# A change to a kernel

A Trainium2 kernel in raw Bass. Each change is traced through the code before it is run; then its result is given, and at the end why.

## The inputs

The reference program's inputs, by name, type and shape:

~~~text
x: float32 [8, 256, 256]
itok_B_6_14: int32 [8]
condB_dt: float32 [8]
L0_cond_ln_g: float32 [256]
L0_cond_ln_b: float32 [256]
L0_cond_subj_emb: float32 [32, 64]
L0_cond_hyp_w1: float32 [64, 128]
L0_cond_hyp_b1: float32 [128]
L0_cond_hyp_w2: float32 [128, 128]
L0_cond_hyp_b2: float32 [128]
L0_cond_sty_w1: float32 [128, 64]
L0_cond_sty_b1: float32 [64]
L0_cond_sty_w2: float32 [64, 512]
L0_cond_sty_b2: float32 [512]
L0_cond_router_w: float32 [256, 8]
L0_cond_exp_w1: float32 [8, 256, 1024]
L0_cond_exp_b1: float32 [8, 1024]
L0_cond_exp_w2: float32 [8, 1024, 256]
L0_cond_exp_b2: float32 [8, 256]
L1_cond_A_grid: float32 [2, 256, 256]
L1_cond_B_grid: float32 [3, 256, 256]
~~~

## The kernel

This version passes the check below. Parts that the changes do not touch are left out, as marked.

~~~python
from contextlib import ExitStack
import numpy as np
import concourse.bass as bass
from concourse import mybir
ALU = mybir.AluOpType
ACT = mybir.ActivationFunctionType
F32 = mybir.dt.float32
F32R = mybir.dt.float32r
BF16 = mybir.dt.bfloat16
F16 = mybir.dt.float16
I32 = mybir.dt.int32
AX_X = mybir.AxisListType.X
P = 128
NB, T, D = 8, 256, 256
N = NB * T
NJ = N // P
KD = D // P
E, FF, TOPK = 8, 1024, 2
S_SUB, SE, SH = 32, 64, 128
FB = FF // P
ST = 256
TB = ST // P
ROWS = N * TOPK // P
NC = ROWS + E - 1
# ... lines 25 to 37 stand in the diff
C_NEXT = C_EDGE + 24
C_ALL = C_NEXT + KD * P
def width(s):
# ... lines 41 to 46 stand in the diff
def turn_bank(s):
    return 5 if s == 1 else 4
def cols_of_parity(s):
    return sum(width(n) for n in range(s % 2, s + 1, 2))
def stencil(n):
    d1, d2 = np.zeros((n, n)), np.zeros((n, n))
# ... lines 53 to 60 left out
def constants():
    c = np.zeros((P, C_ALL), np.float32)
    p = np.arange(P)
    c[:, C_IDENT:C_IDENT + P] = np.eye(P)
    c[:, C_BEFORE:C_BEFORE + P] = p[:, None] < p[None, :]
    c[:, C_LATER:C_LATER + NJ * E] = np.tile(np.arange(E) > 0, NJ)
    lead = np.array([first_col(s) for s in range(NS)])
# ... lines 68 to 74 stand in the diff
        for n, m in enumerate((0.5 * d2, d1)):
            c[2 * q + n, C_NEXT + P * q + row % P] = m[row, other]
    c[:, C_D1:C_D1 + KD * T] = d1.T.reshape(KD, P, T).transpose(1, 0, 2).reshape(P, -1)
    c[:, C_D2:C_D2 + KD * T] = 0.5 * d2.T.reshape(KD, P, T).transpose(1, 0, 2).reshape(P, -1)
    for n, (m, w, own) in enumerate(((d2, 0.5, 1.0), (d1, -1.0, 0.0), (d1, 1.0, 0.0))):
# ... lines 80 to 92 left out
def pack(inputs):
    out = np.zeros((P, SMALL_ALL + B1_ALL), np.float32)
    b1 = np.asarray(inputs["L0_cond_exp_b1"])
    out[:, SMALL_ALL:] = b1.reshape(E, FB, P).transpose(2, 0, 1).reshape(P, B1_ALL)
    for name, (rows, cols, at) in SMALL.items():
        a = np.asarray(inputs["L0_cond_" + name])
        if name == "router_w":
            a = a.reshape(KD, P, E).transpose(1, 0, 2)
        elif a.ndim == 1 and cols > 1:
            a = a.reshape(cols, P).T
        out[:rows, at:at + cols] = a.reshape(rows, cols)
# ... lines 104 to 110 stand in the diff
            return ctx.enter_context(nc.sbuf_tensor(name, shape, dt_))
        def sem(name):
            return ctx.enter_context(nc.semaphore(name))
        psum = ctx.enter_context(nc.psum_tensor("psum", [P, 8, 512], F32))
        banks = [psum[:, i, :] for i in range(8)]
        x_sb = sb("x_sb", [P, NJ, D])
        cst = sb("cst", [P, C_ALL])
        ident = cst[:, C_IDENT:C_IDENT + P]
# ... lines 119 to 125 stand in the diff
        b1_all = sb("b1_all", [P, E, FB])
        grid = sb("grid", [P, 5, KD, D])
        gr = sb("gr", [P, 3, KD * D])
        dt_b = sb("dt_b", [P, NB])
        dt_n = sb("dt_n", [P, NB])
        edge_w = sb("edge_w", [P, 2, 2 * KD, 8])
        edge_t = sb("edge_t", [P, KD, 8])
        with ExitStack() as phase:
            def own(name, shape, dt_=F32):
                return phase.enter_context(nc.sbuf_tensor(name, shape, dt_))
# ... lines 136 to 139 left out
            relu = own("relu", [P, BANKS, 2, ST])
            slot_h = own("slot_h", [P, 2, 2, KD, ST], F32R)
# ... lines 142 to 149 stand in the diff
            def own(name, shape, dt_=F32):
                return phase.enter_context(nc.sbuf_tensor(name, shape, dt_))
            h_pre = own("h_pre", [P, KD, N])
            hT = own("hT", [P, KD, N])
            own("w_split_first", [P, 10240])
            z = own("z", [P, 4, D])
            tok = own("tok", [P, NC, TOPK * NJ], F16)
            own("w_split_last", [P, 6144 - 1024 - TOPK * NJ * NC // 2])
# ... lines 158 to 214 left out
            low_f = own("low_f", [P, TOPK * NJ], F16)
            col_f = own("col_f", [P, TOPK * NJ], F16)
            row_of = own("row_of", [P, P, TOPK * NJ], F16)
            col_of = own("col_of", [P, NC, TOPK * NJ], F16)
            token_of = own("token_of", [P, TOPK * NJ], F16)
            e_cmp = own("e_cmp", [NS, 2, E])
            e_sum = own("e_sum", [NS, 1])
            own("gathered_part", [P, 2 * NS * E + NS - 2 * E - 1])
            second = own("second", [P, NC])
# ... lines 224 to 229 stand in the diff
        rw_sb = part("router_w").rearrange("p (k e) -> p k e", k=KD)
        emb, hw1, hw2, sw1, sw2 = (part(n) for n in ("subj_emb", "hyp_w1", "hyp_w2", "sty_w1", "sty_w2"))
        hb1, hb2, sbi1, sbi2 = (part(n) for n in ("hyp_b1", "hyp_b2", "sty_b1", "sty_b2"))
        ln_gain, ln_offset = part("ln_g"), part("ln_b")
# ... lines 234 to 241 stand in the diff
            NEXT = [own(f"t_next_{par}", [P, 2 * D]) for par in range(2)]
            FD = [psum[:, 4 + 2 * par:6 + 2 * par, :].rearrange("p b n -> p (b n)") for par in range(2)]
            SUM = [psum[:, 2 * par:2 * par + 2, :].rearrange("p q (i d) -> p i q d", i=2) for par in range(2)]
            edge_p = own("edge_p", [P, 2, 2, 4, 2, 4])
        x_in = [sem(f"x_in{i}") for i in range(4)]
# ... lines 247 to 278 left out
        first_sent = sem("first_sent")
# ... lines 280 to 285 left out
        l1_done, relu_ok, hid_hi, hid_lo, l2_done = (sem("l1_done"), sem("relu_ok"), sem("hid_hi"),
                                                     sem("hid_lo"), sem("l2_done"))
        pool_go = sem("pool_go")
        part_ok = sem("part_ok")
        tr_done, y_ok = sem("tr_done"), sem("y_ok")
        y_left = sem("y_left")
        l2_half, y_half = sem("l2_half"), sem("y_half")
# ... lines 293 to 325 stand in the diff
            return k if m is None else TURNS * m + (k - TURNS)
        def landed(k, m):
            return 16 * (k // 2 + 1) if m is None else 8 * TURNS * m + 16 * (k // 2 + 1) - 8 * TURNS
        def moved(k, m):
            per = 16 * cols_of_parity(TURNS - 1)
            return 16 * cols_of_parity(k) if m is None else per * m + 16 * cols_of_parity(k) - per
        def single(k, m):
            return k // 3 if m is None else TURNS // 3 * m + k // 3 - TURNS // 3
# ... lines 334 to 337 left out
        CHUNK = 8
# ... lines 339 to 345 left out
        def _(sp):
            for i in range(4):
                sp.dma_start(x_sb[:, 4 * i:4 * i + 4, :], x_tok[:, 4 * i:4 * i + 4, :]).then_inc(x_in[i], 16)
                if i == 0:
                    sp.dma_start(small_sb[:, :], small[:, 0:SMALL_ALL]).then_inc(sty_in, 16)
            def load(dst, src, s):
                sp.dma_start(dst, src).then_inc(s, 16)
# ... lines 353 to 358 left out
            for b in range(NB):
                sp.wait_ge(*rows_taken(b))
# ... lines 361 to 363 left out
            def load_w1(k, m):
                s, par = at_slot(k, m), k % 2
                e = sp.value_load(e_idx[0:1, bass.DynSlice(s, 1)], min_val=0, max_val=E - 1)
                sp.wait_ge(w1_hi, s - 1)
                sp.wait_ge(w1_lo, s - 1)
                sp.dma_start(w1_raw[par].rearrange("p (k f) -> p k f", k=KD),
                             w1_of[:, bass.DynSlice(e, 1), :, :].rearrange("p e k f -> p (e k) f")
                             ).then_inc(w1_in[par], 16)
            def load_w2(k, m):
                s, par = at_slot(k, m), k % 2
                e = sp.value_load(e_idx[0:1, bass.DynSlice(s, 1)], min_val=0, max_val=E - 1)
                sp.wait_ge(w2_hi, s - 1)
                sp.wait_ge(w2_lo, s - 1)
# ... lines 377 to 382 stand in the diff
            for s in range(2):
                sp.dma_start(w1_raw[s].rearrange("p (k f) -> p k f", k=KD),
                             w1_of[:, bass.DynSlice(first_e[s], 1), :, :].rearrange("p e k f -> p (e k) f")
                             ).then_inc(w1_in[s], 16)
            sp.wait_ge(rows_in[0], moved(0, None))
            for s in range(2):
                sp.dma_start(w2_raw[s].rearrange("p (b d) -> p b d", b=FB),
                             w2_of[:, bass.DynSlice(first_e[s], 1), :, :].rearrange("p e b d -> p (e b) d")
# ... lines 391 to 395 left out
            with sp.Fori(1, ROUNDS + 1) as m:
                for k in range(FIRST - 1, FIRST - 1 + TURNS):
                    load_w1(k + 1, m)
                    load_w2(k, m)
            for k in range(NS - 2, NS):
                if k < NS - 1:
                    load_w1(k + 1, None)
                load_w2(k, None)
            sp.wait_ge(l2_done, NS)
# ... lines 405 to 417 stand in the diff
                    sp.wait_ge(t_mm, g - 1)
                else:
                    sp.wait_ge(next_clear, par + 1)
                for n, (u, ready) in enumerate(((U2, t_u2), (U1, t_u1))):
                    sp.wait_ge(ready, g + 1)
                    for q, row in ((0, 0), (1, P - 1)):
                        sp.dma_start(NEXT[par][2 * q + n:2 * q + n + 1, :].rearrange("p (i d) -> p i d", i=2),
# ... lines 425 to 427 left out
            for g in range(LAST):
                if g + 1 < LAST:
                    rows_next(g + 1)
                sp.wait_ge(t_relu, g + 1)
                sp.dma_start(out_tok[:, 4 * g:4 * g + 4, :],
                             OUT[g % 2].rearrange("p (j d) -> p j d", j=4)).then_inc(out_dma[g % 2], 16)
            for q in range(2):
                sp.wait_ge(t_relu, NPAIR + q)
                sp.dma_start(out_tok[:, 4 * LAST + q:4 * LAST + 4:2, :],
                             OUT[LAST % 2].rearrange("p (i q d) -> p q i d", i=2, q=2)[:, q]).then_inc(out_dma[2], 16)
            sp.wait_ge(out_dma[0], 16 * (NPAIR // 2))
# ... lines 439 to 444 stand in the diff
                act.dma_start(dst, src).then_inc(s, 16)
            load(id_i[:, :], ids.rearrange("(a b) -> a b", a=1).partition_broadcast(S_SUB), sty_in)
# ... lines 447 to 452 stand in the diff
                act.wait_ge(sty_pe, i + 1)
                if i == 0:
                    last = act.activation(se_t[:, :], banks[1][0:SE, 0:NB], ACT.Copy)
                elif i == 1:
                    last = act.activation(hy1[:, :], banks[1][:, 8:8 + NB], ACT.Relu, bias=hb1[:, 0:1])
                elif i == 2:
                    last = act.activation(hy2[:, :], banks[1][:, 16:16 + NB], ACT.Identity, bias=hb2[:, 0:1])
                elif i == 3:
                    last = act.activation(sy1[:, :], banks[1][0:SH // 2, 24:24 + NB], ACT.Relu, bias=sbi1[:, 0:1])
                else:
                    for c in range(4):
                        last = act.activation(sty[:, c, :], banks[1][:, 32 + 8 * c:40 + 8 * c], ACT.Identity,
                                              bias=sbi2[:, c:c + 1])
# ... lines 466 to 472 left out
            def styled(b):
                act.wait_ge(aff_ok, b + 1)
                for k in range(KD):
                    last = act.activation(hT[:, k, T * b:T * b + T], h_pre[:, k, T * b:T * b + T], ACT.Identity,
                                          bias=aff_b[:, b, k:k + 1], scale=aff_a[:, b, k:k + 1])
                last.then_inc(ht_ok, 1)
            def rows(b):
                at = rows_bank(b)
                act.wait_ge(back_t, b + 1)
                act.activation(h_tok[:, 2 * b:2 * b + 2, 0:KD * P + E], psum[:, at:at + 2, 0:KD * P + E],
                               ACT.Copy).then_inc(htok_act, 1)
# ... lines 484 to 493 left out
            act.activation(gexp[:, :, :], gabs[:, :, :], ACT.Exp, scale=-1.0).then_inc(sty_act, 1)
            act.wait_ge(sty_act, 7)
            act.activation(gln[:, :, :], gexp[:, :, :], ACT.Ln, bias=ones8[:, 0:1]).then_inc(sty_act, 1)
# ... lines 497 to 506 left out
                styled(b)
            for b in BY_SCALAR[1:]:
# ... lines 509 to 514 stand in the diff
                if not first:
                    act.wait_ge(l1_done, BANKS * (s - 1))
                act.activation(w_split[:, 0, par, 0, :], w1_raw[par], ACT.Copy).then_inc(w1_hi, 1)
            def split_w2(k, m):
                s, par = at_slot(k, m), k % 2
                act.wait_ge(w2_in[par], landed(k, m))
                if k >= 2:
                    act.wait_ge(l2_done, s - 1)
                act.activation(w_split[:, 1, par, 0, :], w2_raw[par], ACT.Copy).then_inc(w2_hi, 1)
            def split_h(k, m):
# ... lines 525 to 528 left out
                act.activation(slot_h[:, par, 0, :, 0:n],
                               banks[turn_bank(k)].rearrange("p (k n) -> p k n", k=KD)[:, :, 0:n],
                               ACT.Copy).then_inc(h_hi, 1)
            def relus(k, m, bank):
# ... lines 533 to 536 left out
                for i in range(2):
                    blk = 2 * bank + i
                    bias = b1_cur[:, par, blk:blk + 1]
# ... lines 540 to 545 left out
                last.then_inc(part_ok if width(k) == 1 else relu_ok, 1)
            def high(k, m, bank):
                s, par, n = at_slot(k, m), k % 2, P * width(k)
                act.wait_ge(relu_ok, BANKS * s + bank + 1)
                if k >= 2 and bank == 0:
                    act.wait_ge(l2_done, s - 1)
                act.activation(hid[:, par, 0, 2 * bank:2 * bank + 2, 0:n], relu[:, bank, :, 0:n],
                               ACT.Relu if width(k) == 1 else ACT.Copy).then_inc(hid_hi, 1)
            def step(k, m, last_slot=False):
                s, par = at_slot(k, m), k % 2
                e = act.value_load(e_idx[0:1, bass.DynSlice(s, 1)], min_val=0, max_val=E - 1)
                act.activation(b1_cur[:, par, :],
                               b1_all[:, bass.DynSlice(e, 1), :].rearrange("p e b -> p (e b)"),
                               ACT.Copy).then_inc(b1_ok, 1)
# ... lines 560 to 585 left out
            with act.Fori(1, ROUNDS + 1) as m:
                for k in range(FIRST, FIRST + TURNS):
                    step(k, m)
            step(NS - 1, None, last_slot=True)
            def relu_out(g):
# ... lines 591 to 593 left out
                act.activation(OUT[g % 2].rearrange("p (i q d) -> p q i d", i=2, q=2),
                               psum[:, 2 * (g % 2):2 * (g % 2) + 2, :].rearrange("p q (i d) -> p q i d", i=2),
# ... lines 596 to 602 stand in the diff
                for i in range(2):
                    last = act.activation(GG[g % 2][:, 512 * i:512 * i + 512],
# ... lines 605 to 639 stand in the diff
                if q == 0:
                    act.wait_ge(out_dma[(NPAIR - 1) % 2], 16 * ((NPAIR - 1) // 2))
                act.activation(OUT[(NPAIR - 1) % 2].rearrange("p (i q d) -> p q i d", i=2, q=2)[:, q],
                               banks[2 * ((NPAIR - 1) % 2) + q].rearrange("p (i d) -> p i d", i=2),
                               ACT.Relu).then_inc(t_relu, 1)
        @block.gpsimd
        def _(pool):
# ... lines 647 to 651 left out
            for i in range(NB + 3):
                if i < NB:
                    pool.wait_ge(var1_ok, i + 1)
                    pool.tensor_scalar(var1[:, 2 * i:2 * i + 2], mv1[:, 2 * i:2 * i + 2, 1], 1e-5, None,
                                       ALU.add).then_inc(eps1_ok, 1)
# ... lines 657 to 659 left out
                if i >= 3:
                    pool.wait_ge(var2_ok, i - 2)
                    pool.tensor_scalar(var2[:, i - 3, :], mv2[:, i - 3, :, 1], 1e-8, None,
                                       ALU.add).then_inc(eps2_ok, 1)
# ... lines 664 to 669 left out
            number(col_of[:, :, :], [[1, NC], [0, TOPK * NJ]])
            number(row_of[:, :, :], [[1, P], [0, TOPK * NJ]])
            def gather(k, m):
                s, par = at_slot(k, m), k % 2
                pool.wait_ge(src_ok, s + 1)
                if k >= 2:
                    pool.wait_ge(tr_done, s - 1)
                pool.sem_inc(pool_go, 1)
# ... lines 678 to 731 stand in the diff
                if g >= 2:
                    pool.wait_ge(t_mm, g - 1)
                pool.tensor_tensor(GF[g % 2], GG[g % 2], field(g), ALU.mult).then_inc(t_gf_pool, 1)
            def merge(g):
                pool.wait_ge(t_s, g + 1)
                pool.wait_ge(t_gf_pool, g + 1)
                pool.tensor_tensor(PP[g % 2], PP[g % 2], GF[g % 2], ALU.add).then_inc(t_s_pool, 1)
# ... lines 739 to 753 stand in the diff
        @block.tensor
        def _(pe):
            def style(i):
                if i == 0:
                    pe.wait_ge(sty_in, 32)
                    pe.wait_ge(sty_dve, 1)
                    last = pe.matmul(banks[1][0:SE, 0:NB], emb[:, :], oh_s[:, :], start=True, stop=True)
# ... lines 761 to 809 left out
            rank = banks[2][:, 0:(NJ + 1) * E]
            pe.matmul(rank, before_bf[:, :], m_bf[:, :, :].rearrange("p j e -> p (j e)"), start=True, stop=False)
            for d in range(1, NJ + 1):
# ... lines 813 to 818 stand in the diff
            for t in range(TOPK * NJ):
                if t % CHUNK == 0:
                    pe.wait_ge(ohrow_ok, t // CHUNK + 1)
                last = pe.matmul(banks[1][:, 128:128 + NC], oh_row[:, :, t], tok[:, :, t],
                                 start=(t == 0), stop=(t == TOPK * NJ - 1))
            last.then_inc(perm_mm, 1)
            def turn(k, m):
                s, par = at_slot(k, m), k % 2
                bank = turn_bank(k)
                pe.wait_ge(rows_in[par], moved(k, m))
# ... lines 829 to 837 left out
            def layer1(j, m):
# ... lines 839 to 843 left out
                for blk in range(FB):
# ... lines 845 to 850 left out
                    if width(j) == 1:
                        both = banks[bank][:, ST * (blk % 2):ST * (blk % 2) + ST].rearrange("p (h n) -> p h n", h=2)
                        for k in range(KD):
                            at = (k * FB + blk) * P
# ... lines 855 to 858 left out
                    for k in range(KD if width(j) == TB else 0):
                        for w, h in PARTS:
                            at = (k * FB + blk) * P
# ... lines 862 to 867 left out
            def layer2(k, m, halves=False):
# ... lines 869 to 872 left out
                if halves or width(k) == 1:
                    pe.wait_ge(y_ok, s - 1)
                elif k >= 1:
                    pe.wait_ge(y_ok, s)
                for t in range(width(k)):
# ... lines 878 to 892 left out
                    if halves and t == 0:
                        last.then_inc(l2_half, 1)
                last.then_inc(l2_done, 1)
# ... lines 896 to 901 left out
            for k in range(FIRST):
                step(k, None)
            with pe.Fori(1, ROUNDS + 1) as m:
                for k in range(FIRST, FIRST + TURNS):
# ... lines 906 to 913 stand in the diff
                last.then_inc(t_open, 1)
            def rows_mm(g, q, w, v, k, i=None):
                v = v.rearrange("p (i q d) -> p q i d", i=2, q=2)
                out = banks[2 * (g % 2) + q].rearrange("p (i d) -> p i d", i=2)
# ... lines 918 to 920 left out
            def own_rows(g, col, u):
                for q in range(2):
                    at = col + T * q + P * q
                    rows_mm(g, q, cst[:, at:at + P], u[g % 2], q)
            def all_rows(g, col, u, i=None):
                for q in range(2):
                    for k in range(2):
                        at = col + T * k + P * q
# ... lines 929 to 940 left out
            for g in range(NPAIR):
# ... lines 942 to 947 left out
                pe.wait_ge(t_u2, g + 1)
# ... lines 949 to 958 left out
            for i in range(2):
                pe.wait_ge(t_u1, NPAIR + i)
                all_rows(LAST, C_D1, U1, i)
        @block.vector
        def _(dve):
            steps = [0]
            def link(ins):
                steps[0] += 1
                ins.then_inc(chain, 1)
                dve.wait_ge(chain, steps[0])
# ... lines 969 to 972 left out
            def front(i, tokens=True, channels=True):
# ... lines 974 to 977 left out
                if do_tok:
                    if i % 2 == 0:
                        dve.wait_ge(x_in[i // 2], 16)
# ... lines 981 to 999 left out
                if do_aff:
                    dve.wait_ge(rs2_ok, b1)
                    dve.tensor_tensor(aff_a[:, b0:b1, :], rs2[:, b0:b1, :],
                                      gam[:, :, b0:b1].rearrange("p k b -> p b k"), ALU.mult).then_inc(aff_a_ok, b1 - b0)
# ... lines 1004 to 1012 left out
                if do_aff:
                    dve.wait_ge(aff_a_ok, b1)
                    dve.tensor_tensor(aff_m[:, b0:b1, :], mv2[:, b0:b1, :, 0], aff_a[:, b0:b1, :],
                                      ALU.mult).then_inc(aff_m_ok, b1 - b0)
# ... lines 1017 to 1019 left out
            def rows(b):
                dve.wait_ge(back_t, b + 1)
                at = rows_bank(b)
                dve.tensor_copy(h_tok[:, 2 * b:2 * b + 2, 0:KD * P + E],
                                psum[:, at:at + 2, 0:KD * P + E]).then_inc(htok_ok, 1)
            for i in range(NB + 4):
                if i == 2:
# ... lines 1027 to 1029 left out
                    dve.tensor_scalar(oh_s[:, :], id_f[:, :], cst[0:S_SUB, C_PART:C_PART + 1], None,
                                      ALU.is_equal).then_inc(sty_dve, 1)
                if i == 2:
# ... lines 1033 to 1036 left out
                    dve.sem_inc(eye_ok, 1)
# ... lines 1038 to 1059 left out
            for c, src in enumerate((lg, lg2[:, :, :])):
# ... lines 1061 to 1063 left out
                link(dve.scalar_tensor_tensor(out=oh[:, c, :, :], in0=nth[:, :, :], scalar=1.0, in1=eq[:, :, :],
                                              op0=ALU.is_equal, op1=ALU.mult))
                if c == 0:
                    link(dve.scalar_tensor_tensor(out=lg2[:, :, :], in0=oh[:, 0, :, :], scalar=-3e38,
                                                  in1=lg, op0=ALU.mult, op1=ALU.add))
            dve.tensor_tensor(m_bf[:, 0:NJ, :], oh[:, 0, :, :], oh[:, 1, :, :], ALU.add).then_inc(m_ok, 1)
            dve.tensor_tensor(gap[:, :], mx[:, 1, :], mx[:, 0, :], ALU.subtract).then_inc(gap_ok, 1)
            dve.wait_ge(e2_ok, 1)
# ... lines 1072 to 1077 stand in the diff
            link(dve.tensor_scalar(tl_i[:, 1, :], cnt_i[:, :], P.bit_length() - 1, 1, ALU.arith_shift_right,
                                   ALU.bitwise_and))
            link(dve.tensor_copy(tl_f[:, :, :], tl_i[:, :, :]))
            chained(dve.tensor_tensor_scan(t_end[:, 0, :], ones8[:, :], tl_f[:, 0, :], 0.0, ALU.mult, ALU.add))
            link(dve.tensor_tensor_scan(t_end[:, 1, :], ones8[:, :], tl_f[:, 1, :], 0.0, ALU.mult, ALU.add))
            link(dve.tensor_tensor(t_off[:, :, :], t_end[:, :, :], tl_f[:, :, :], ALU.subtract))
            dve.tensor_scalar(e_cmp[:, 0, :], t_off[0:NS, 0, :], cst[0:NS, C_SLOT:C_SLOT + 1], None, ALU.is_le)
            chained(dve.tensor_scalar(base[:, :], t_off[:, 0, :], float(ST), None, ALU.mult))
# ... lines 1086 to 1093 left out
            dve.tensor_reduce(e_sum[:, :], e_cmp[:, 1, 1:E], AX_X, ALU.add).then_inc(e_sum_ok, 1)
# ... lines 1095 to 1103 left out
            dve.tensor_copy(e_idx[:, :], banks[4][0:1, 0:NS]).then_inc(e_ok, 1)
# ... lines 1105 to 1114 left out
            dve.tensor_tensor(oh_col[:, :, :], by_tile(col_f[:, :], NC), col_of[:, :, :],
                              ALU.is_equal).then_inc(ohcol_ok, 1)
            dve.wait_ge(ohcol_ok, 1)
            dve.tensor_tensor(tok[:, :, :], oh_col[:, :, :], by_tile(token_of[:, :], NC),
                              ALU.mult).then_inc(tok_ok, 1)
            for n in range(TC // CHUNK):
                at = slice(CHUNK * n, CHUNK * n + CHUNK)
                dve.tensor_tensor(
                    oh_row[:, :, at],
                    low_f[:, at].rearrange("p (a t) -> p a t", a=1).broadcast_to([P, P, CHUNK]), row_of[:, :, at],
                    ALU.is_equal).then_inc(ohrow_ok, 1)
            dve.wait_ge(perm_mm, 1)
            num = banks[1][:, 128:128 + NC]
            link(dve.tensor_scalar(minus[:, :], num, -1.0, None, ALU.mult))
# ... lines 1129 to 1148 stand in the diff
                dve.tensor_tensor(w_split[:, 0, par, 1, :], w1_raw[par], w_split[:, 0, par, 0, :].bitcast(F32),
                                  ALU.subtract).then_inc(w1_lo, 1)
# ... lines 1151 to 1161 left out
            def add_halves(k, m, bank):
                dve.wait_ge(part_ok, BANKS * single(k, m) + bank + 1)
                dve.tensor_tensor(relu[:, bank, :, 0:P], banks[bank].rearrange("p (i n) -> p i n", i=2)[:, :, 0:P],
                                  relu[:, bank, :, P:ST], ALU.add).then_inc(relu_ok, 1)
# ... lines 1166 to 1176 left out
            def finish(k, m, halves=False):
                s, par, w = at_slot(k, m), k % 2, width(k)
                e = dve.value_load(e_idx[0:1, bass.DynSlice(s, 1)], min_val=0, max_val=E - 1)
                if k >= 2:
                    dve.wait_ge(y_out[par], moved(k - 2, m))
                at = column(k, m)
                dve.tensor_copy(dst_cur[:, par, 0:w], dst_i[:, bass.DynSlice(at, w)]).then_inc(dst_ok, 1)
                bias = b2_all[:, bass.DynSlice(e, 1), :]
                def left(t0, t1):
                    return dve.tensor_tensor(y_sb[:, par, t0:t1, :], psum[:, out_bank(k) + t0:out_bank(k) + t1, 0:D],
                                             bias.broadcast_to([P, t1 - t0, D]), ALU.add)
                def right(t0, t1):
# ... lines 1189 to 1204 stand in the diff
            dve.wait_ge(rows_in[1], moved(1, None))
            low_w1(1, None)
# ... lines 1207 to 1256 left out
            dve.tensor_scalar(gr[:, 0:2, :], gr[:, 0:2, :], 0.5, None, ALU.mult).then_inc(grids_ok, 1)
            finish(NS - 3, None)
            for bank in range(BANKS):
                low_hid(NS - 1, None, bank)
            low_w2(NS - 1, None)
            finish(NS - 2, None)
            finish(NS - 1, None, halves=True)
            dve.wait_ge(grids_ok, 1)
# ... lines 1265 to 1284 stand in the diff
                return v.rearrange("p (a n) -> p a n", a=1).broadcast_to([P, 2, 512])
            def rows_of(v):
# ... lines 1287 to 1291 left out
            def products(g):
# ... lines 1293 to 1302 left out
                for i in range(2 if g == 0 else 1):
                    at = slice(i, i + 1) if g == 0 else slice(0, 2)
                    dve.wait_ge(t_fd, i + 1 if g == 0 else 2 * g + 2)
# ... lines 1306 to 1314 left out
                dve.tensor_reduce(rows_of(PP[par])[:, :, 0:D:D - 1], edge_p[:, par, 0, :, :, :], AX_X,
                                  ALU.add).then_inc(t_s, 1)
                dve.tensor_tensor(wide(U2[par]), over(B0), wide(f), ALU.mult).then_inc(t_u2, 1)
                bv, cv = rows_of(b), rows_of(CC[par])
                dve.tensor_reduce(cv[:, :, 0:D:D - 1], edge_p[:, par, 1, :, :, :], AX_X, ALU.add)
                chained(dve.tensor_tensor(wide(b), over(gr[:, 2, :]), wide(f), ALU.mult))
                dve.tensor_tensor(wide(a), over(A0), wide(f), ALU.mult)
                dve.wait_ge(chain, steps[0])
# ... lines 1323 to 1329 stand in the diff
        'L1_cond_A_grid', 'L1_cond_B_grid']
def kernel(**inputs):
# ... lines 1332 to 1335 left out
    given = {name: np.ascontiguousarray(inputs[name]) for name in _INS}
# ... lines 1337 to 1343 left out
~~~

## The check

Each version is built for the chip and then run in the instruction-level simulator with its race detector on. The run must end, and the outputs must be finite and agree with the reference within bounds. A version can fail by a data race, a semaphore race, a deadlock, NaN or inf, wrong values, a read of memory that it has not written, or a refusal by the build. The simulator fills memory that was never written with NaN and refuses most reads of bytes that still belong to an earlier tile.

## Change 1, to the kernel above

~~~diff
--- before.py
+++ after.py
@@ -25,13 +25,13 @@
 PAIRS, SINGLES = ROWS // TB, E - 1
 NS = PAIRS + SINGLES
 BANKS = FB // 2
-EMPTY = 8192.0
 C_IDENT = 0
 C_PART = C_IDENT + P
-C_BEFORE = C_PART + 2
+C_BEFORE = C_PART + 1
 C_LATER = C_BEFORE + P
 C_SLOT = C_LATER + NJ * E
-C_FRONT = C_SLOT + 2
+C_SPARE = C_SLOT + 2
+C_FRONT = C_SPARE + NC
 C_D1 = C_FRONT
 C_D2 = C_D1 + KD * T
 C_EDGE = C_D2 + KD * T
@@ -41,6 +41,7 @@
     return 1 if s % 3 == 2 else TB
 def first_col(s):
     return ROWS + s // 3 if s % 3 == 2 else 2 * (2 * (s // 3) + s % 3)
+TURNS = 6
 def out_bank(s):
     return (5, 6, 5)[s % 3]
 LAST_BANKS = (0, 4)
@@ -68,7 +69,7 @@
     c[0:NS, C_SLOT] = lead // TB
     c[0:NS, C_SLOT + 1] = np.where(lead < ROWS, E, NC - 1 - lead)
     c[:, C_PART] = p
-    c[:, C_PART + 1] = p + 1
+    c[:, C_SPARE:C_SPARE + NC] = 1 + N + p[:, None] + P * (np.arange(NC)[None, :] % TB)
     d1, d2 = stencil(T)
     for q in range(KD):
         row, other = (P - 1, P) if q == 0 else (P, P - 1)
@@ -104,7 +105,8 @@
     return out
 def moe_then_stencil(nc, x, ids, dt, exp_w1, exp_b1, exp_w2, exp_b2, a_grid, b_grid, small, consts, out):
     h_rows = nc.dram_tensor("h_rows", (1 + N, D), F32, kind="Internal").ap()
-    y_rows = nc.dram_tensor("y_rows", (TOPK * N, D), F32, kind="Internal").ap()
+    f_rows = nc.dram_tensor("f_rows", (2 + N + TB * P, D), F32, kind="Internal").ap()
+    g_rows = nc.dram_tensor("g_rows", (1 + TOPK * N, 1), F32, kind="Internal").ap()
     ctx = ExitStack()
     with ctx:
         def sb(name, shape, dt_=F32):
@@ -119,7 +121,7 @@
         gates = sb("gates", [P, TOPK, NJ])
         mx = sb("mx", [P, TOPK, NJ])
         dst_i = sb("dst_i", [P, NC], I32)
-        src_i = sb("src_i", [P, NC + TB], I32)
+        idx_i = sb("idx_i", [P, NC + TB, 2], I32)
         e_idx = sb("e_idx", [1, NS], I32)
         ones8 = sb("ones8", [P, E])
         b2_all = sb("b2_all", [P, E, D])
@@ -142,8 +144,10 @@
             gathered = own("gathered", [P, 2, TB, D])
             y_sb = own("y_sb", [P, 2, TB, D])
             b1_cur = own("b1_cur", [P, 2, FB])
-            src_cur = own("src_cur", [P, 2, TB], I32)
+            idx_cur = own("idx_cur", [P, 2, TB, 2], I32)
             dst_cur = own("dst_cur", [P, 2, TB], I32)
+            gate_cur = own("gate_cur", [P, TURNS, TB])
+            b2_last = own("b2_last", [P, TB, D])
         w1_raw = [raw_a[:, i, :] for i in range(2)]
         w2_raw = [raw_b[:, i, :] for i in range(2)]
         with ExitStack() as phase:
@@ -224,6 +228,8 @@
             empty = own("empty", [P, NC])
             token = own("token", [P, NC])
             minus = own("minus", [P, NC])
+            own("index_part", [P, 800])
+            gate_t = own("gate_t", [TOPK * NJ, P])
         def part(name):
             rows, cols, at = SMALL[name]
             return small_sb[0:rows, at:at + cols]
@@ -234,8 +240,6 @@
         with ExitStack() as phase:
             def own(name, shape, dt_=F32):
                 return phase.enter_context(nc.sbuf_tensor(name, shape, dt_))
-            Y1, Y2 = ([own(f"{n}_{g}", [P, 4 * D])[:, :] for g in range(NB // 2)] for n in ("t_y1", "t_y2"))
-            F0, FV = ([own(f"{n}_0", [P, 4 * D])[:, :]] for n in ("t_f0", "t_f"))
             GG, GF, PA, PB, CC, U1, U2, PP, OUT = (
                 [own(f"{n}_{par}", [P, 4 * D])[:, :] for par in range(2)]
                 for n in ("t_keep", "t_kept", "t_a0f", "t_b2f", "t_d1b2f", "t_u1", "t_b0f", "t_pf", "t_out"))
@@ -293,33 +297,41 @@
         src_ok, dst_ok = sem("src_ok"), sem("dst_ok")
         rows_in = [sem(f"rows_in{i}") for i in range(2)]
         y_out = [sem(f"y_out{i}") for i in range(2)]
-        y_in = [[sem(f"y{c}_in{g}") for g in range(NB // 2)] for c in range(TOPK)]
-        y_first = [[sem(f"y{c}_first{i}") for i in range(2)] for c in range(TOPK)]
-        t_first = sem("t_first")
-        t_f, t_u2 = sem("t_f"), sem("t_u2")
+        f_in = [sem(f"f_in{g}") for g in range(NB // 2)]
+        f_first = [sem(f"f_first{i}") for i in range(2)]
+        f_init = sem("f_init")
+        gates_ok, gates_turned, gates_left, gates_out = (sem("gates_ok"), sem("gates_turned"), sem("gates_left"),
+                                                         sem("gates_out"))
+        gate_in = [sem(f"gate_in{i}") for i in range(2)]
+        gate_idx_ok = sem("gate_idx_ok")
+        y_gated = sem("y_gated")
+        b2_gated = sem("b2_gated")
+        t_u2 = sem("t_u2")
         t_u1, t_s, t_mm, t_relu = (sem(n) for n in ("t_u1", "t_s", "t_mm", "t_relu"))
         t_open, t_seed = sem("t_open"), sem("t_seed")
         next_clear = sem("next_clear")
         next_in = [sem(f"next_in{par}") for par in range(2)]
-        y1_added = {g: sem(f"y1_added{g}") for g in range(2, NB // 2)}
-        y2_added = {g: sem(f"y2_added{g}") for g in range(2, NB // 2)}
-        t_keep, t_fd, t_gated = sem("t_keep"), sem("t_fd"), sem("t_gated")
-        t_f_pool = sem("t_f_pool")
+        t_keep, t_fd = sem("t_keep"), sem("t_fd")
         t_gf_pool, t_s_pool = sem("t_gf_pool"), sem("t_s_pool")
         out_dma = [sem(f"out_dma{i}") for i in range(3)]
         grids_ok = sem("grids_ok")
         x_tok = x.rearrange("b (q p) d -> p (b q) d", p=P)
         out_tok = out.rearrange("b (q p) d -> p (b q) d", p=P)
         h_rows_tok = h_rows[1:1 + N, :].rearrange("(j p) d -> p j d", p=P)
-        y_rows_tok = y_rows.rearrange("(c j p) d -> c p j d", c=TOPK, p=P)
+        f_rows_tok = f_rows[1:1 + N, :].rearrange("(j p) d -> p j d", p=P)
         w1_of = exp_w1.rearrange("e (k p) f -> p e k f", p=P)
         w2_of = exp_w2.rearrange("e (b p) d -> p e b d", b=FB)
         block = ctx.enter_context(nc.Block())
         NPAIR = NB // 2
         LAST = NPAIR - 1
         def field(g):
-            return FV[0] if g == 0 else x_sb[:, 4 * g:4 * g + 4, :].rearrange("p j d -> p (j d)")
-        TURNS = 6
+            return x_sb[:, 4 * g:4 * g + 4, :].rearrange("p j d -> p (j d)")
+        def field_in(engine, g):
+            if g > 0:
+                engine.wait_ge(f_in[g], 16)
+            else:
+                engine.wait_ge(f_first[0], 16)
+                engine.wait_ge(f_first[1], 16)
         FIRST, ROUNDS = 4, 3
         assert NS == FIRST + TURNS * ROUNDS + 1
         def at_slot(k, m):
@@ -377,6 +389,11 @@
                 sp.dma_start(w2_raw[par].rearrange("p (b d) -> p b d", b=FB),
                              w2_of[:, bass.DynSlice(e, 1), :, :].rearrange("p e b d -> p (e b) d")
                              ).then_inc(w2_in[par], 16)
+            for i in range(4):
+                sp.wait_ge(x_in[i], 16)
+                sp.dma_start(f_rows_tok[:, 4 * i:4 * i + 4, :], x_sb[:, 4 * i:4 * i + 4, :]).then_inc(f_init, 16)
+            sp.dma_start(f_rows[1 + N:1 + N + TB * P, :].rearrange("(t p) d -> p t d", p=P),
+                         x_sb[:, 0:TB, :]).then_inc(f_init, 16)
             sp.wait_ge(e_ok, 1)
             sp.wait_ge(back_t, NB)
             first_e = [sp.value_load(e_idx[0:1, s:s + 1], min_val=0, max_val=E - 1) for s in range(2)]
@@ -405,13 +422,9 @@
             for par in range(2):
                 sp.wait_ge(y_out[par], 16 * cols_of_parity(NS - 1 - par))
             for i in range(2):
-                for c, buf in enumerate((Y1, Y2)):
-                    sp.dma_start(buf[0][:, 2 * D * i:2 * D * i + 2 * D].rearrange("p (j d) -> p j d", j=2),
-                                 y_rows_tok[c, :, 2 * i:2 * i + 2, :]).then_inc(y_first[c][i], 16)
+                sp.dma_start(x_sb[:, 2 * i:2 * i + 2, :], f_rows_tok[:, 2 * i:2 * i + 2, :]).then_inc(f_first[i], 16)
             for g in range(1, NPAIR):
-                for c, buf in enumerate((Y1, Y2)):
-                    sp.dma_start(buf[g].rearrange("p (j d) -> p j d", j=4),
-                                 y_rows_tok[c, :, 4 * g:4 * g + 4, :]).then_inc(y_in[c][g], 16)
+                sp.dma_start(x_sb[:, 4 * g:4 * g + 4, :], f_rows_tok[:, 4 * g:4 * g + 4, :]).then_inc(f_in[g], 16)
             def rows_next(g):
                 par = g % 2
                 if g >= 2:
@@ -439,6 +452,8 @@
             sp.wait_ge(out_dma[1], 16 * (NPAIR // 2 - 1))
             sp.wait_ge(out_dma[2], 32)
             sp.wait_ge(hrows_out, 16 * (NJ + 1))
+            sp.wait_ge(f_init, 16 * 5)
+            sp.wait_ge(gates_out, 32)
         @block.scalar
         def _(act):
             def load(dst, src, s):
@@ -447,6 +462,7 @@
             load(cst[:, 0:C_BEFORE], consts[:, 0:C_BEFORE], ident_in)
             load(cst[:, C_BEFORE:C_FRONT], consts[:, C_BEFORE:C_FRONT], cst_in)
             load(h_rows[0:1, :], x[0, 0:1, :], hrows_out)
+            load(g_rows[0:1, :], x[0, 0:1, 0:1], gates_out)
             act.wait_ge(half_set, 1)
             act.activation(warm[:, :], half[:, :], ACT.Copy)
             def style(i):
@@ -509,6 +525,10 @@
                 rows(b)
             act.wait_ge(gap_ok, 1)
             act.activation(e2[:, :], gap[:, :], ACT.Exp).then_inc(e2_ok, 1)
+            act.wait_ge(gates_turned, 1)
+            act.activation(gate_t[:, :], banks[5][0:TOPK * NJ, 0:P], ACT.Copy).then_inc(gates_left, 1)
+            act.wait_ge(gates_left, 1)
+            load(g_rows[1:1 + TOPK * N, :].rearrange("(r p) d -> r (p d)", p=P), gate_t[:, :], gates_out)
             def split_w1(k, m, first=False):
                 s, par = at_slot(k, m), k % 2
                 act.wait_ge(w1_in[par], landed(k, m))
@@ -596,7 +616,7 @@
                                ACT.Relu).then_inc(t_relu, 1)
             act.wait_ge(grids_ok, 1)
             act.wait_ge(l2_done, NS)
-            act.wait_ge(y_ok, NS)
+            act.wait_ge(y_gated, NS)
             def keep(g):
                 if g >= 2:
                     act.wait_ge(t_gf_pool, g - 1)
@@ -605,35 +625,21 @@
                                           grid[:, 3, :, :].rearrange("p q d -> p (q d)"), ACT.Identity,
                                           bias=ones8[:, 0:1], scale=dt_n[:, 2 * g + i:2 * g + i + 1])
                 last.then_inc(t_keep, 1)
-            def gated(g):
-                for c, y in enumerate((Y1, Y2)):
-                    act.wait_ge(y_in[c][g], 16)
-                    for j in range(4):
-                        yj = y[g][:, D * j:D * j + D]
-                        last = act.activation(yj, yj, ACT.Copy, scale=gates[:, c, 4 * g + j:4 * g + j + 1])
-                    last.then_inc(t_gated, 1)
             keep(0)
+            keep(1)
             for g in range(NPAIR):
                 if g >= 2:
                     act.wait_ge(t_u1, g - 1)
                 for i in range(2):
-                    if g == 0 and i == 0:
-                        act.wait_ge(t_first, 1)
-                    elif g == 0:
-                        act.wait_ge(t_f, 1)
-                    elif g == 1:
-                        act.wait_ge(t_f_pool, 2)
+                    if g == 0:
+                        act.wait_ge(f_first[i], 16)
                     else:
-                        act.wait_ge(y2_added[g], 16)
+                        act.wait_ge(f_in[g], 16)
                     act.activation(FD[g % 2][:, 512 * i:512 * i + 512], field(g)[:, 512 * i:512 * i + 512],
                                           ACT.Copy, scale=dt_b[:, 2 * g + i:2 * g + i + 1]).then_inc(t_fd, 1)
-                if g == 0:
-                    gated(1)
-                if g < NPAIR - 1:
-                    keep(g + 1)
-                if g < NPAIR - 2:
-                    gated(g + 2)
                 if g >= 1:
+                    if g < NPAIR - 1:
+                        keep(g + 1)
                     relu_out(g - 1)
             for q in range(2):
                 act.wait_ge(t_mm, NPAIR + q)
@@ -678,54 +684,55 @@
                 for t in range(width(k)):
                     pool.indirect_dma_start(
                         out=gathered[:, par, t, :], out_offset=None, in_=h_rows,
-                        in_offset=bass.IndirectOffsetOnAxis(ap=src_cur[:, par, t:t + 1], axis=0),
+                        in_offset=bass.IndirectOffsetOnAxis(ap=idx_cur[:, par, t, 0:1], axis=0),
                     ).then_inc(rows_in[par], 16)
+            def gather_gates(k, m):
+                par = k % 2
+                for t in range(width(k)):
+                    pool.indirect_dma_start(
+                        out=gate_cur[:, k % TURNS, t:t + 1], out_offset=None, in_=g_rows,
+                        in_offset=bass.IndirectOffsetOnAxis(ap=idx_cur[:, par, t, 1:2], axis=0),
+                    ).then_inc(gate_in[par], 16)
             def scatter(k, m, halves=False):
                 s, par = at_slot(k, m), k % 2
-                pool.wait_ge(y_half if halves else y_ok, 1 if halves else s + 1)
+                pool.wait_ge(y_half if halves else y_gated, 1 if halves else s + 1)
                 pool.wait_ge(dst_ok, s + 1)
+                if k >= 1:
+                    pool.wait_ge(y_out[1 - par], moved(k - 1, m))
                 pool.sem_inc(pool_go, 1)
                 for t in range(width(k)):
                     if halves and t == 1:
-                        pool.wait_ge(y_ok, s + 1)
+                        pool.wait_ge(y_gated, s + 1)
                     pool.indirect_dma_start(
-                        out=y_rows, out_offset=bass.IndirectOffsetOnAxis(ap=dst_cur[:, par, t:t + 1], axis=0),
-                        in_=y_sb[:, par, t, :], in_offset=None, bounds_check=TOPK * N - 1, oob_is_err=False,
+                        out=f_rows, out_offset=bass.IndirectOffsetOnAxis(ap=dst_cur[:, par, t:t + 1], axis=0),
+                        in_=y_sb[:, par, t, :], in_offset=None, compute_op=ALU.add,
                     ).then_inc(y_out[par], 16)
             pool.wait_ge(hrows_out, 16 * (NJ + 1))
-            for k in range(FIRST):
+            gather(0, None)
+            pool.sem_inc(first_sent, 1)
+            gather(1, None)
+            pool.wait_ge(gates_out, 32)
+            pool.wait_ge(gate_idx_ok, 1)
+            gather_gates(0, None)
+            gather_gates(1, None)
+            for k in range(2, FIRST):
                 gather(k, None)
-                if k == 0:
-                    pool.sem_inc(first_sent, 1)
+                gather_gates(k, None)
+            pool.wait_ge(f_init, 16 * 5)
             for k in range(2, FIRST):
                 gather(k + 2, None)
+                gather_gates(k + 2, None)
                 scatter(k - 2, None)
             with pool.Fori(1, ROUNDS + 1) as m:
                 for k in range(FIRST, FIRST + TURNS):
                     gather(k + 2, m)
+                    gather_gates(k + 2, m)
                     scatter(k - 2, m)
             scatter(NS - 3, None)
             scatter(NS - 2, None)
             scatter(NS - 1, None, halves=True)
-            def plus(g, c):
-                pool.wait_ge(t_gated, c + 1)
-                if c == 1:
-                    pool.wait_ge(t_f_pool, 1)
-                pool.tensor_tensor(field(g), field(g), (Y1, Y2)[c][g], ALU.add).then_inc(t_f_pool, 1)
-            def add_y1(g):
-                pool.wait_ge(t_gated, 2 * g - 1)
-                pool.dma_start(field(g), Y1[g], accum_op=ALU.add).then_inc(y1_added[g], 16)
-            def add_y2(g):
-                pool.wait_ge(t_gated, 2 * g)
-                pool.wait_ge(y1_added[g], 16)
-                pool.dma_start(field(g), Y2[g], accum_op=ALU.add).then_inc(y2_added[g], 16)
             def center(g):
-                if g == 0:
-                    pool.wait_ge(t_f, 1)
-                elif g == 1:
-                    pool.wait_ge(t_f_pool, 2)
-                else:
-                    pool.wait_ge(y2_added[g], 16)
+                field_in(pool, g)
                 pool.wait_ge(t_keep, g + 1)
                 if g >= 1:
                     pool.wait_ge(t_u1, g)
@@ -739,15 +746,9 @@
             for par in range(2):
                 pool.memset(NEXT[par][:, :], 0.0).then_inc(next_clear, 1)
             center(0)
-            plus(1, 0)
-            plus(1, 1)
-            add_y1(2)
             center(1)
-            add_y2(2)
             merge(1)
-            add_y1(3)
             center(2)
-            add_y2(3)
             merge(2)
             center(3)
             merge(3)
@@ -813,6 +814,9 @@
                 last = pe.matmul(rank[:, E * d:E * (NJ + 1)], ones_bf[:, :],
                                  m_bf[:, 0:NJ + 1 - d, :].rearrange("p j e -> p (j e)"), start=False, stop=(d == NJ))
             last.then_inc(rank_ok, 1)
+            pe.wait_ge(gates_ok, 1)
+            pe.transpose(banks[5][0:TOPK * NJ, 0:P], gates[:, :, :].rearrange("p c j -> p (c j)"),
+                         ident).then_inc(gates_turned, 1)
             pe.wait_ge(e_sum_ok, 1)
             pe.matmul(banks[4][0:1, 0:NS], e_sum[:, :], ident[0:NS, 0:NS], start=True, stop=True).then_inc(e_turned, 1)
             pe.wait_ge(tok_ok, 1)
@@ -906,8 +910,10 @@
                     step(k, m)
             layer2(NS - 1, None, halves=True)
             pe.wait_ge(grid_in, 64)
-            pe.wait_ge(y_first[0][0], 16)
+            pe.wait_ge(y_gated, NS)
             for par in range(2):
+                if par == 1:
+                    pe.wait_ge(f_first[0], 16)
                 for q in range(2):
                     last = pe.matmul(banks[2 * par + q], ident, cst[:, C_D1:C_D1 + KD * T], start=True, stop=False,
                                      skip_group_check=True)
@@ -1072,6 +1078,7 @@
             link(dve.tensor_scalar(den[:, :], e2[:, :], 1.0, None, ALU.add))
             link(dve.reciprocal(gates[:, 0, :], den[:, :]))
             link(dve.tensor_tensor(gates[:, 1, :], e2[:, :], gates[:, 0, :], ALU.mult))
+            dve.sem_inc(gates_ok, 1)
             dve.wait_ge(rank_ok, 1)
             link(dve.tensor_scalar(cnt_i[:, :], banks[2][:, NJ * E:(NJ + 1) * E], float(P - 1), None, ALU.add))
             chained(dve.tensor_scalar(tl_i[:, 0, :], cnt_i[:, :], ST.bit_length() - 1, None, ALU.arith_shift_right))
@@ -1129,20 +1136,23 @@
             def row_read(out, at):
                 return dve.scalar_tensor_tensor(out=out, in0=minus[:, at], scalar=1.0, in1=num[:, at],
                                                 op0=ALU.max, op1=ALU.max)
-            row_read(src_cur[:, :, :].rearrange("p s t -> p (s t)"), slice(0, 2 * TB)).then_inc(src_ok, 2)
-            row_read(src_i[:, 0:NC], slice(0, NC))
-            dve.memset(src_i[:, NC:NC + TB], 1)
+            row_read(idx_cur[:, :, :, 0].rearrange("p s t -> p (s t)"), slice(0, 2 * TB)).then_inc(src_ok, 2)
+            row_read(idx_i[:, 0:NC, 0], slice(0, NC))
+            dve.memset(idx_i[:, NC:NC + TB, :], 1)
             row_read(token[:, :], slice(0, NC))
             dve.tensor_scalar(second[:, :], num, 0.0, float(N), ALU.is_lt, ALU.mult)
-            link(dve.tensor_scalar(empty[:, :], num, 0.0, EMPTY, ALU.is_equal, ALU.mult))
-            link(dve.tensor_tensor(second[:, :], second[:, :], empty[:, :], ALU.add))
-            link(dve.scalar_tensor_tensor(out=dst_i[:, :], in0=token[:, :], scalar=-1.0, in1=second[:, :],
-                                          op0=ALU.add, op1=ALU.add))
+            link(dve.scalar_tensor_tensor(out=empty[:, :], in0=num, scalar=0.0, in1=cst[:, C_SPARE:C_SPARE + NC],
+                                          op0=ALU.is_equal, op1=ALU.mult))
+            dve.tensor_tensor(idx_cur[:, :, :, 1].rearrange("p s t -> p (s t)"), token[:, 0:2 * TB],
+                              second[:, 0:2 * TB], ALU.add).then_inc(gate_idx_ok, 1)
+            dve.tensor_tensor(idx_i[:, 0:NC, 1], token[:, :], second[:, :], ALU.add)
+            link(dve.tensor_tensor(dst_i[:, :], token[:, :], empty[:, :], ALU.add))
             def source(k, m):
                 s, par, w = at_slot(k, m), k % 2, width(k)
                 dve.wait_ge(rows_in[par], moved(k - 2, m))
+                dve.wait_ge(gate_in[par], moved(k - 2, m))
                 at = column(k, m)
-                dve.tensor_copy(src_cur[:, par, 0:w], src_i[:, bass.DynSlice(at, w)]).then_inc(src_ok, 1)
+                dve.tensor_copy(idx_cur[:, par, 0:w, :], idx_i[:, bass.DynSlice(at, w), :]).then_inc(src_ok, 1)
             def low_w1(k, m):
                 s, par = at_slot(k, m), k % 2
                 dve.wait_ge(w1_hi, s + 1)
@@ -1189,16 +1199,27 @@
                     return dve.tensor_tensor(y_sb[:, par, t0:t1, :], y_sb[:, par, t0:t1, :],
                                              psum[:, out_bank(k) + t0:out_bank(k) + t1, D:2 * D], ALU.add)
                 if halves:
-                    for t, (done, out) in enumerate(((l2_half, y_half), (l2_done, y_ok))):
+                    dve.wait_ge(gate_in[par], moved(k, m))
+                    for t in range(w):
+                        dve.tensor_scalar(b2_last[:, t, :], bias.rearrange("p e d -> p (e d)"),
+                                          gate_cur[:, k % TURNS, t:t + 1], None, ALU.mult).then_inc(b2_gated, 1)
+                    dve.wait_ge(b2_gated, w)
+                    for t, (done, out) in enumerate(((l2_half, y_half), (l2_done, y_gated))):
                         dve.wait_ge(done, 1 if t == 0 else s + 1)
-                        dve.tensor_tensor(y_sb[:, par, t:t + 1, :],
-                                          banks[LAST_BANKS[t]][:, 0:D].rearrange("p (t d) -> p t d", t=1),
-                                          bias, ALU.add).then_inc(out, 1)
+                        dve.scalar_tensor_tensor(out=y_sb[:, par, t, :], in0=banks[LAST_BANKS[t]][:, 0:D],
+                                                 scalar=gate_cur[:, k % TURNS, t:t + 1], in1=b2_last[:, t, :],
+                                                 op0=ALU.mult, op1=ALU.add).then_inc(out, 1)
                     return
                 dve.wait_ge(l2_done, s + 1)
                 left(0, w).then_inc(y_left, 1)
                 dve.wait_ge(y_left, s + 1)
                 right(0, w).then_inc(y_ok, 1)
+                dve.wait_ge(gate_in[par], moved(k, m))
+                dve.wait_ge(y_ok, s + 1)
+                for t in range(w):
+                    last = dve.tensor_scalar(y_sb[:, par, t, :], y_sb[:, par, t, :], gate_cur[:, k % TURNS, t:t + 1],
+                                             None, ALU.mult)
+                last.then_inc(y_gated, 1)
             dve.wait_ge(first_sent, 1)
             low_w1(0, None)
             low_h(0, None)
@@ -1265,20 +1286,6 @@
             def edge_cols(v):
                 ends = v.rearrange("p r (s c) -> p r s c", c=4)
                 return ends[:, :, 0:D // 4:D // 4 - 1, :]
-            def add_up():
-                for i in range(2):
-                    for c, y, dst in ((0, Y1, F0), (1, Y2, FV)):
-                        dve.wait_ge(y_first[c][i], 16)
-                        for j in range(2 * i, 2 * i + 2):
-                            at = slice(D * j, D * j + D)
-                            last = dve.scalar_tensor_tensor(
-                                out=dst[0][:, at], in0=y[0][:, at], scalar=gates[:, c, j:j + 1],
-                                in1=x_sb[:, j, :] if c == 0 else F0[0][:, at], op0=ALU.mult, op1=ALU.add)
-                        if c == 0:
-                            link(last)
-                    if i == 0:
-                        last.then_inc(t_first, 1)
-                last.then_inc(t_f, 1)
             def wide(v):
                 return v.rearrange("p (i n) -> p i n", i=2)
             def over(v):
@@ -1323,7 +1330,6 @@
                 link(dve.tensor_tensor(cv[:, :, 1:D - 1], bv[:, :, 2:D], bv[:, :, 0:D - 2], ALU.subtract))
                 for at in (slice(0, 1024),) if g < LAST else (slice(0, 512), slice(512, 1024)):
                     dve.tensor_tensor(U1[par][:, at], CC[par][:, at], a[:, at], ALU.subtract).then_inc(t_u1, 1)
-            add_up()
             for g in range(NPAIR):
                 products(g)
 _INS = ['x', 'itok_B_6_14', 'condB_dt', 'L0_cond_exp_w1', 'L0_cond_exp_b1', 'L0_cond_exp_w2', 'L0_cond_exp_b2',
~~~

### Trace

1. Hunks in order.
- Constants: `C_PART` narrows to one column. `C_SPARE` adds NC = 39 columns, and `TURNS = 6` moves up.
- DRAM: `y_rows` becomes `f_rows` (2306 rows), and `g_rows` (4097 x 1) is new.
- SBUF: `idx_i`, `idx_cur`, `gate_cur`, `b2_last`, `gate_t` are new. The Y1/Y2/F0/FV buffers go.
- Semaphores: the y/t_f family is replaced by `f_in`, `f_first`, `f_init`, the gates group, `gate_in`, `gate_idx_ok`, `y_gated`, `b2_gated`.
- SP: writes x into `f_rows` and later reloads it into `x_sb`.
- ACT: copies turned gates from bank 5 and DMAs them to `g_rows`. The stencil loop is reordered.
- Pool: gate gathers, accumulating scatters, simpler stencil.
- PE: a transpose into bank 5, and changed seed waits.
- DVE: index arithmetic, gating in `finish`; `add_up` goes.

2. Indices. `token` is max(|num|, 1), which is 1+token for a real entry, and `second` is 0 or 2048. The gate index is therefore 1 + cN + token, matching `"(r p) d -> r (p d)"` on the [32,128] transpose of `(c j)`. An empty entry has `token` 1 and `second` 0, so it reads `g_rows` row 1, written from `gate_t` and finite. The destination is 1+token, or a spare: 2+2048+p+128(col%2), at most 2305. SP initialises rows 2049..2304, so every accumulated row except 2305 has been written, and that one is never reloaded into `x_sb`.

3. Duplicate destinations? Within one DMA spares differ by p. Within a pair the even first column makes the two tiles use different spare halves, and one expert's tokens are distinct. Across slots, `pool.wait_ge(y_out[1 - par], moved(k - 1, m))` applies: slot 1 waits for 32 on y_out[0]. At k=2, m=1 it waits for 80+32-80 = 32 on y_out[1], slot 1's total. The last, slot 22, waits for `moved(21, None)`. Since slot k-1 waited for k-2, all are serialised. The Trainium skill's DMA page says another access between an accumulate's read and write is lost, and that the completion semaphore gives the order. That order is present here.

4. Initial x against the first scatter: `pool.wait_ge(f_init, 16 * 5)` covers five DMAs. Reloading `x_sb` while f_init still reads it? SP waits for all y_out, which follow Pool's f_init wait. Closed.

5. Gate counts. `gather_gates(k)` adds 16 per column to `gate_in[par]`. `source(k)` waits for moved(k-2) before replacing `idx_cur`, so k and k-2 never share an ambiguous count. `gate_cur[k % 6]`: when slot K is gathered, Pool has already passed scatter(K-5), whose y_gated wait covers finish(K-6). The surplus slot 23 uses column 39, which holds memset index 1, and ring entry 5, last used by slot 17. No printed `wait_ge` names the count of that final transfer, and no later printed access needs its bytes.

6. Does waiting for gates deadlock? PE finishes rank, then waits for gates_ok. DVE signals it before waiting for rank_ok. ACT sends e2 before waiting for gates_turned. Pool sends gathers 0 and 1 and first_sent before gates_out 32. No cycle shows.

7. DVE gating. `right` increments y_ok, then DVE waits for gate_in and y_ok before scaling in place. The same-engine read after write is therefore guarded. The last slot forms two `b2_last` tiles and waits for `b2_gated` 2. y_half then y_gated reach 1 and 23. The fused op has one PSUM tensor input, which is legal.

8. Stencil storage. The nine named pairs take 18432 floats, NEXT 1024 and edge_p 128: 19584. The placeholders imply that `w_split` alone spans floats 8192 to 24576, so y_sb lies beyond the stencil. GG starts early in that phase, and ACT waits for l2_done NS and y_gated NS first. Pool's memset follows the last scatter's y_gated wait. Bank 0 and bank 4 reads finish before y_gated 23, which PE and ACT await.

9. Stencil waits. keep(0) and keep(1) fill both GG halves. keep(2) waits for t_gf_pool 1, supplied by center(0). FD(0) halves wait for f_first 0 and 1, others for f_in[g]; Pool uses `field_in`. Closed.

10. `gate_t` sits after an 800-float placeholder. Its overlap with the expert-phase buffers needs omitted lines 158 to 214 and cannot be formed. If it lay in y_sb, finish(0) would still follow source(2)'s gate_in wait, hence gates_out.

11. Bank 5. PE: `pe.transpose(banks[5][0:TOPK * NJ, 0:P], ...)`. ACT: `act.activation(gate_t[:, :], banks[5][0:TOPK * NJ, 0:P], ACT.Copy).then_inc(gates_left, 1)`. Who writes bank 5 next? `turn_bank(1)` is 5, so turn(1) writes it. Its printed wait is `rows_in[1]` >= 32. That comes from Pool gather(1), from src_ok 2, from DVE `row_read`, from perm_mm on PE. None of these passes through ACT's gate copy. `gates_left` is awaited only by ACT itself, and Pool's gates_out wait stands after gather(1).

12. Could another edge close it? layer1(0) needs ACT's split_w1(0), which follows the copy in ACT's queue. If turn(1) came after layer1(0), it would be ordered. But layer1(0) also needs both parts of h for slot 0, by which time bank 4 is free. The separate bank for s == 1 makes sense only if turn(1) is issued before that. Lines 829 to 837 and 896 to 901 are left out, so this ordering is an inference. No hunk adds a `gates_left` wait to PE.

13. Earlier bank 5 content: ACT's `front` reads precede e2 on its queue, and gates_ok follows e2, so the transpose itself is safe. The PSUM page says engines on one bank and quadrant collide whatever the address, with reads included. A PE write beside this ACT read is therefore a hazard even at different columns.

14. Weighing: accumulation, counts and stencil reuse close. The remaining fault is ACT's read of bank 5 against turn(1)'s write, with no printed ordering edge and a strong hint that turn(1) runs early. The forecast is a data race there, qualified by the omitted PE lines.

Verdict before the run: it fails with a data race (chance of passing: 46 in 100).

### Result

The version passed the check.

## Why change 1 passed

A near version failed with a data race:

~~~text
RaceCondition: Single-core race (core 0)
READ(f_rows) without proper synchronization with prior op WRITE(f_rows) that updates y_out0 to 304, but this READ only waited on y_out0 >= 288. Both are SDMA packets (numbered per (queue, engine) ring, over the whole run, in the order their producers registered them): prior is packet #117 on SWDGE queue 0 (qPoolDynamic) engine 0; current is packet #118 on SWDGE queue 0 (qPoolDynamic) engine 0: same ring (engine 0), but no packet from #117 up to (not including) #118 carries DMB, and a bit on the later packet itself orders nothing before it. Remedy: DMB on the earlier packet (or one between them [cut]
[cut]
~~~

From that version to this one:

~~~diff
--- before.py
+++ after.py
@@ -28,8 +28,9 @@
 C_IDENT = 0
 C_PART = C_IDENT + P
-C_BEFORE = C_PART + 2
+C_BEFORE = C_PART + 1
 C_LATER = C_BEFORE + P
 C_SLOT = C_LATER + NJ * E
-C_FRONT = C_SLOT + 2
+C_SPARE = C_SLOT + 2
+C_FRONT = C_SPARE + NC
 C_D1 = C_FRONT
 C_D2 = C_D1 + KD * T
@@ -69,5 +70,5 @@
     c[0:NS, C_SLOT + 1] = np.where(lead < ROWS, E, NC - 1 - lead)
     c[:, C_PART] = p
-    c[:, C_PART + 1] = 1 + N + p
+    c[:, C_SPARE:C_SPARE + NC] = 1 + N + p[:, None] + P * (np.arange(NC)[None, :] % TB)
     d1, d2 = stencil(T)
     for q in range(KD):
@@ -105,5 +106,5 @@
 def moe_then_stencil(nc, x, ids, dt, exp_w1, exp_b1, exp_w2, exp_b2, a_grid, b_grid, small, consts, out):
     h_rows = nc.dram_tensor("h_rows", (1 + N, D), F32, kind="Internal").ap()
-    f_rows = nc.dram_tensor("f_rows", (2 + N + P, D), F32, kind="Internal").ap()
+    f_rows = nc.dram_tensor("f_rows", (2 + N + TB * P, D), F32, kind="Internal").ap()
     g_rows = nc.dram_tensor("g_rows", (1 + TOPK * N, 1), F32, kind="Internal").ap()
     ctx = ExitStack()
@@ -392,5 +393,6 @@
                 sp.wait_ge(x_in[i], 16)
                 sp.dma_start(f_rows_tok[:, 4 * i:4 * i + 4, :], x_sb[:, 4 * i:4 * i + 4, :]).then_inc(f_init, 16)
-            sp.dma_start(f_rows[1 + N:1 + N + P, :], x_sb[:, 0, :]).then_inc(f_init, 16)
+            sp.dma_start(f_rows[1 + N:1 + N + TB * P, :].rearrange("(t p) d -> p t d", p=P),
+                         x_sb[:, 0:TB, :]).then_inc(f_init, 16)
             sp.wait_ge(e_ok, 1)
             sp.wait_ge(back_t, NB)
@@ -1140,5 +1142,6 @@
             row_read(token[:, :], slice(0, NC))
             dve.tensor_scalar(second[:, :], num, 0.0, float(N), ALU.is_lt, ALU.mult)
-            link(dve.tensor_scalar(empty[:, :], num, 0.0, cst[:, C_PART + 1:C_PART + 2], ALU.is_equal, ALU.mult))
+            link(dve.scalar_tensor_tensor(out=empty[:, :], in0=num, scalar=0.0, in1=cst[:, C_SPARE:C_SPARE + NC],
+                                          op0=ALU.is_equal, op1=ALU.mult))
             dve.tensor_tensor(idx_cur[:, :, :, 1].rearrange("p s t -> p (s t)"), token[:, 0:2 * TB],
                               second[:, 0:2 * TB], ALU.add).then_inc(gate_idx_ok, 1)
~~~

The easiest place to break was the pair of accumulating scatters in one slot. Both are issued with no wait between their completions, and with `compute_op=ALU.add` each reads its destination row and writes it later. Any row named by both would race.

Real entries cannot clash, because a pair holds distinct tokens of one expert. Empty entries could. With the 1 that `token` holds for an empty entry, `P * (np.arange(NC)[None, :] % TB)` sends an even column to rows 2050+p and an odd one to 2178+p. `first_col` of a pair is even, so its two tiles always differ. `f_rows` covers rows up to 2305, and the fifth `f_init` DMA covers rows up to 2304.

Between slots, `pool.wait_ge(y_out[1 - par], moved(k - 1, m))` gives the order.

The near version used `1 + N + p` for every column. Its message has a write taking `y_out0` to 304 and a read that waited only for 288. Even slots through 20 supply 18 columns, or 288, and 304 is the nineteenth. So the pair is likely the two tiles of slot 22, with equal spare rows. The message gives the missing order. The DMA page of the Trainium skill gives the rule: two DMAs on one engine are not ordered, and an accumulate must wait for the semaphore of an earlier DMA that accesses the same bytes.

On a chip. No chip run of this version is shown, and a pass in the simulator leaves that open.

The trace in hindsight. The forecast failed at steps 12 and 14; what step 13 says of the transpose and of bank collisions holds. Step 11 listed the waits leading to `rows_in[1]`, found none through `act.activation(gate_t[:, :], banks[5][0:TOPK * NJ, 0:P], ACT.Copy)`, and treated that as no order.

Step 12 then found a real path: ACT's `split_w1` stands after the copy on ACT's queue, so anything PE issues behind a wait on `w1_hi` is ordered. It set this aside on the assumption that `turn_bank(1)` being 5 means turn(1) runs early. A separate bank proves no such schedule, and PE's step order is not printed. The printed code therefore supported an open question, not a race verdict. The run reports no conflict on bank 5, though which edge orders it stays unseen.

Step 3 was right and held the deciding point: different spare halves within a pair, and a wait between slots. Its values of 32 recount correctly. So do the row limit 2305 in step 2, surplus slot 23 in step 5 and the 19584 floats in step 8.

To carry over. When a scatter becomes an accumulating one, check that DMAs issued without a completion wait between them share no destination row, dummy rows for empty entries included, and that every other pair has such a wait.
